# A change to a kernel

A Trainium2 kernel in raw Bass. Each change is traced through the code before it is run; then its result is given, and at the end why.

## The inputs

From the reference program:

~~~python
kernel_name = 'mk_adaln_ffn_d2_seqx_r4_42fb34'
~~~

The reference program's inputs, by name, type and shape:

~~~text
x: float32 [4, 512, 512]
fside_BxSxS_0: float32 [4, 512, 512]
cond_512: float32 [4, 128]
L0_cond_w: float32 [512]
L0_cond_u: float32 [512]
L0_ffn_W: float32 [512, 512]
L0_ffn_gate_w: float32 [8, 512]
L0_ffn_A: float32 [8, 16, 512]
L0_ffn_B: float32 [8, 512, 16]
L1_cond_w: float32 [512]
L1_cond_u: float32 [512]
L1_ffn_router_w: float32 [512, 8]
L1_ffn_Wa: float32 [8, 512, 128]
L1_ffn_Wb: float32 [8, 128, 512]
~~~

## The kernel

This version passes the check below. Parts that the changes do not touch are left out, as marked.

~~~python
from contextlib import ExitStack
from math import log
import concourse.bass as bass
from concourse import mybir
F32 = mybir.dt.float32
F32R = mybir.dt.float32r
U32 = mybir.dt.uint32
ALU = mybir.AluOpType
ACT = mybir.ActivationFunctionType
AX = mybir.AxisListType
P = 128
B, T, C = 4, 512, 512
CT = C // P
TT = T // P
NE = 8
RANK0 = 16
ALPHA = 16.0
CLAMP = 30.0
DEN_MIN = 1e-8
X_MIN = -43.0
LN_TINY = 2.0 ** -63
NORM_MIN = 1e-12
SS_SCALE = 2.0 ** 20
SMALL = 10
def build(nc, xT, kT, cond, wu_dram, w_ffn0, gate0, lora_a, lora_b, router1, wa1, wb1, out,
          comb_dram):
    with ExitStack() as ctx:
        def sb(name, shape, dt=F32):
            return ctx.enter_context(nc.sbuf_tensor(name, shape, dt))
        def sem(name):
            return ctx.enter_context(nc.semaphore(name))
# ... lines 32 to 34 left out
        cond1 = sb("cond1", [P, CT, T])
        cond1_hi = sb("cond1_hi", [P, CT, T], F32R)
        cond1_lo = sb("cond1_lo", [P, CT, T], F32R)
        wffn = sb("wffn", [P, CT, C])
        wgate = sb("wgate", [P, CT, NE])
        wrouter = sb("wrouter", [P, CT, NE])
# ... lines 41 to 54 left out
        comb = sb("comb", [P, 4, T])
# ... lines 56 to 58 left out
        ident = sb("ident", [P, P])
# ... lines 60 to 79 left out
        cw = sb("cw", [P, TT, NE])
        rn = sb("rn", [P, TT])
        acc = ctx.enter_context(nc.psum_tensor("acc", [P, 4, T], F32))
        hb = ctx.enter_context(nc.psum_tensor("hb", [P, 3, T], F32))
        mis = ctx.enter_context(nc.psum_tensor("mis", [P, T], F32))
        lgp = [mis[:, 0:32].rearrange("p (t e) -> p t e", t=TT), mis[:, 32:64].rearrange("p (t e) -> p t e", t=TT)]
        ssp = mis[:, 64:64 + TT]
        HALF, QUARTER = NE * C // 2, NE * C // 4
        stage = {(w, h): x_sb[:, i * HALF:(i + 1) * HALF] for w, h, i in ((0, 0, 1), (1, 0, 2), (0, 1, 3), (1, 1, 2))}
        QUARTERS = [(0, 0), (0, 1), (1, 0), (1, 1), (0, 2), (0, 3), (1, 2), (1, 3)]
        cond_bc = comb[:, 0, :]
        x_in, c_in, wu_in, wf_in, wg_in = sem("x_in"), sem("c_in"), sem("wu_in"), sem("wf_in"), sem("wg_in")
        raw_in = {(w, h): sem(f"raw_in{w}{h}") for w in range(2) for h in range(2)}
        k_in = [sem(f"k_in{i}") for i in range(CT)]
        comb_in = [sem(f"comb_in{i}") for i in range(4)]
        comb_out, y_out = sem("comb_out"), sem("y_out")
        consts_done, setup_v, setup_a, decay_done = (sem(n) for n in ("consts_done", "setup_v", "setup_a", "decay_done"))
        kc_done, fwd_done, bwd_done, den_done, ratio_done = (sem(n) for n in ("kc_done", "fwd_done", "bwd_done", "den_done", "ratio_done"))
        exp_done, scaled_done, lnd_done, y_done = (sem(n) for n in ("exp_done", "scaled_done", "lnd_done", "y_done"))
        ekv_done, g_done, num_done = sem("ekv_done"), sem("g_done"), sem("num_done")
        xc_done, sig_exp, sig_ln, sig_done = (sem(n) for n in ("xc_done", "sig_exp", "sig_ln", "sig_done"))
        cond_done = [sem("cond0_done"), sem("cond1_done")]
        squared, sq_added = sem("squared"), sem("sq_added")
        logits_done, small, edl_done, cw_done = sem("logits_done"), sem("small"), sem("edl_done"), sem("cw_done")
        lnss_done, ssmax_done, rn_done = sem("lnss_done"), sem("ssmax_done"), sem("rn_done")
        lorah_done, cond0_used, wrep_done, wrep_evac, lorah_used = sem("lorah_done"), sem("cond0_used"), sem("wrep_done"), sem("wrep_evac"), sem("lorah_used")
        ffn0_done, acc_read, ct_done, ct_evac = sem("ffn0_done"), sem("acc_read"), sem("ct_done"), sem("ct_evac")
        h_done, hs_done, hi_done, lo_done, exp_out_done = (sem(n) for n in ("h_done", "hs_done", "hi_done", "lo_done", "exp_out_done"))
        ffn1_done = sem("ffn1_done")
        c1hi_done, c1lo_done = sem("c1hi_done"), sem("c1lo_done")
# ... lines 110 to 112 left out
        GROUPS = [(0, 0), (0, 1), (1, 0), (2, 0), (1, 1), (3, 0), (2, 1), (3, 1)]
        WKV = [(0, 0), (0, 1), (1, 0), (1, 1), (2, 0), (3, 0), (2, 1), (3, 1)]
        APART = [(0, 1), (1, 1)]
        RUNS = [WKV[0:5], WKV[5:7], WKV[7:8]]
        def group(b, l):
            return GROUPS.index((b, l))
        def s_of(b, l, ct):
            return WKV.index((b, l)) * CT + ct
        def sig_of(b, l, ct):
            return group(b, l) * CT + ct
        def acc_count(b, l, o):
            return group(b, l) * CT + o + 1
        def acc_before(b, l, o):
            return acc_count(b, l, o) - CT
        def x_tile(b, ct):
            return x_sb[:, (b * CT + ct) * T:(b * CT + ct + 1) * T]
        def col(t, b, l, ct):
            return t[:, b * 8 + l * 4 + ct:b * 8 + l * 4 + ct + 1]
        TILES = [[(b, l, ct) for b, l in run for ct in range(CT)] for run in RUNS]
        def tile_at(run, n):
            return TILES[run][n] if 0 <= n < len(TILES[run]) else None
        def sig_apart(tile):
            return tile[:2] in APART
        def weights_lo(engine, E, n):
            which, c = QUARTERS[n]
            engine.wait_ge(whi_done, n + 1)
            hi, lo = ((wa_hi, wa_lo), (wb_hi, wb_lo))[which]
            how = ("p e k r -> p (e k r)", "p e o -> p (e o)")[which]
            part = slice(c * QUARTER, (c + 1) * QUARTER)
            raw = stage[which, c // 2][:, c % 2 * QUARTER:(c % 2 + 1) * QUARTER]
            E.tensor_tensor(lo[:].rearrange(how)[:, part], raw,
                            hi[:].rearrange(how)[:, part].bitcast(F32), ALU.subtract).then_inc(wlo_done[n // 4], 1)
        @block.sync
        def _(sp):
            sp.dma_start(cond_bc, cond.partition_broadcast(P)).then_inc(c_in, 16)
            sp.dma_start(wu[:], wu_dram).then_inc(wu_in, 16)
            for ct in range(CT):
                sp.dma_start(k_sb[:, ct, :], kT[0, ct]).then_inc(k_in[ct], 16)
# ... lines 151 to 153 left out
            sp.dma_start(wffn[:], w_ffn0).then_inc(wf_in, 16)
            sp.dma_start(wlora_b[:], lora_b).then_inc(wf_in, 16)
            sp.dma_start(wrouter[:], router1).then_inc(wf_in, 16)
            sp.dma_start(stage[0, 0], wa1[:, 0:HALF]).then_inc(raw_in[0, 0], 16)
            sp.dma_start(stage[1, 0], wb1[:, 0:HALF]).then_inc(raw_in[1, 0], 16)
            sp.dma_start(stage[0, 1], wa1[:, HALF:]).then_inc(raw_in[0, 1], 16)
            def x_load(b):
                sp.wait_ge(x_in, 16 * b)
                sp.dma_start(x_sb[:, b * CT * T:(b + 1) * CT * T], xT[b]).then_inc(x_in, 16)
            def k_load(b, l, *cts):
                for ct in cts:
                    sp.wait_ge(num_done, s_of(b, l, ct) - 3)
                    sp.dma_start(k_sb[:, ct, :], kT[b, ct]).then_inc(k_in[ct], 16)
            def comb_store(f):
                sp.wait_ge(ct_evac, f + 1)
                sp.dma_start(comb_dram, combT).then_inc(comb_out, 16)
                sp.wait_ge(comb_out, f * 16 + 16)
            def comb_load(f, *experts):
                for e in experts:
                    if e >= 4:
                        sp.wait_ge(hs_done, f * 8 + e - 3)
                    elif f > 0:
                        sp.wait_ge(acc_read, acc_count(f - 1, 1, 0))
                    sp.dma_start(comb[:, e % 4, :], comb_dram[e, :].partition_broadcast(P)).then_inc(comb_in[e % 4], 16)
            def store(f):
                for o in range(CT):
                    sp.wait_ge(acc_read, acc_count(f, 1, o))
                    sp.dma_start(out[f, :, o, :], x_tile(f, o)).then_inc(y_out, 16)
            k_load(0, 1, 0, 1, 2, 3)
            sp.wait_ge(wlo_done[0], 2)
            x_load(1)
            k_load(1, 0, 0, 1)
            sp.wait_ge(wlo_done[0], 4)
            sp.dma_start(stage[1, 1], wb1[:, HALF:]).then_inc(raw_in[1, 1], 16)
            k_load(1, 0, 2, 3)
            k_load(1, 1, 0, 1)
            comb_store(0)
            comb_load(0, 0, 1, 2, 3)
            k_load(1, 1, 2, 3)
            comb_load(0, 4, 5)
            sp.wait_ge(wlo_done[1], 4)
            x_load(2)
            x_load(3)
            comb_load(0, 6, 7)
            k_load(2, 0, 0, 1, 2, 3)
            store(0)
# ... lines 200 to 218 left out
        def _(dve):
            V = nc.vector
# ... lines 221 to 247 left out
            def forward(tile):
                b, l, ct = tile
                d = col(dec, b, l, ct).broadcast_to([P, T])
                dve.wait_ge(ekv_done, s_of(b, l, ct) + 1)
                for f in (fd, fn):
                    V.tensor_tensor_scan(f[:, ct, :], d, f[:, ct, :], 0.0, ALU.mult, ALU.add).then_inc(fwd_done, 1)
# ... lines 254 to 264 left out
            def ratio(tile):
                b, l, ct = tile
                s = s_of(b, l, ct)
                dve.wait_ge(y_done, s + 1)
                dve.wait_ge(num_done, s + 1)
                if l == 1 and b > 0:
                    dve.wait_ge(c1lo_done, b * 4 + ct - 3)
                    dve.wait_ge(logits_done, group(b - 1, 1) + 1)
                dst = cond1[:, ct, :] if l else fn[:, ct, :]
                V.scalar_tensor_tensor(dst, fd[:, ct, :], 1.0 / DEN_MIN, fn[:, ct, :], ALU.min, ALU.mult).then_inc(ratio_done, 1)
            def cut_x(tile):
                b, l, ct = tile
                if l == 0:
                    dve.wait_ge(x_in, b * 16 + 16)
                else:
                    dve.wait_ge(acc_read, acc_count(b, 0, ct))
                s = sig_of(b, l, ct)
                if s >= 2:
                    pb, pl = GROUPS[(s - 2) // CT]
                    dve.wait_ge(cond_done[pl], pb * CT + (s - 2) % CT + 1)
                V.tensor_scalar(sig[:, ct % 2, :], x_tile(b, ct), X_MIN, None, ALU.max).then_inc(xc_done, 1)
            def condition1(b, ct):
                dve.wait_ge(sig_done, sig_of(b, 1, ct) + 1)
                dve.wait_ge(ratio_done, s_of(b, 1, ct) + 1)
                V.tensor_tensor(cond1[:, ct, :], cond1[:, ct, :], sig[:, ct % 2, :], ALU.mult).then_inc(cond_done[1], 1)
            def top2(b, l):
                z = group(b, l)
                n0 = z * SMALL
                def sync_to(n):
                    dve.wait_ge(small, n0 + n)
                dve.wait_ge(logits_done, z + 1)
                if l == 0:
                    V.tensor_copy(lg[:], lgp[0]).then_inc(small, 1)
                else:
                    dve.wait_ge(lnss_done, b + 1)
                    V.tensor_scalar(rn[:], rn[:], log(NORM_MIN ** 2 * SS_SCALE), None, ALU.max).then_inc(ssmax_done, 1)
                    dve.wait_ge(rn_done, b + 1)
                    V.tensor_tensor(lg[:], lgp[1], rn[:].unsqueeze(2).broadcast_to([P, TT, NE]), ALU.mult).then_inc(small, 1)
                sync_to(1)
                for t in range(TT):
                    last = V.max(mx[:, t, :], lg[:, t, :])
                last.then_inc(small, 1)
                sync_to(2)
                V.tensor_tensor(dlt[:], mx[:, :, 1], mx[:, :, 0], ALU.subtract).then_inc(small, 1)
                for t in range(TT):
                    last = V.max_index(mi[:, t, :], mx[:, t, :], lg[:, t, :])
                last.then_inc(small, 1)
                sync_to(4)
                V.tensor_copy(idxf[:], mi[:, :, 0:2]).then_inc(small, 1)
                dve.wait_ge(edl_done, z + 1)
                V.tensor_scalar(den2[:], edl[:], 1.0, None, ALU.add).then_inc(small, 1)
                sync_to(5)
                dve.wait_ge(consts_done, 3 + NE)
                V.tensor_tensor(oh[:], iota[:], idxf[:].unsqueeze(3).broadcast_to([P, TT, 2, NE]), ALU.is_equal).then_inc(small, 1)
                sync_to(6)
                V.reciprocal(rec2[:], den2[:]).then_inc(small, 1)
                sync_to(8)
                gain = ALPHA if l == 0 else 1.0
                V.tensor_scalar(wp[:, :, 0], rec2[:], gain, None, ALU.mult)
                V.scalar_tensor_tensor(wp[:, :, 1], edl[:], gain, rec2[:], ALU.mult, ALU.mult).then_inc(small, 1)
                sync_to(9)
                V.tensor_tensor(oh[:], oh[:], wp[:].unsqueeze(3).broadcast_to([P, TT, 2, NE]), ALU.mult).then_inc(small, 1)
                sync_to(10)
                if l == 0:
                    wide = (oh[:, :, j, :].unsqueeze(3).broadcast_to([P, TT, NE, RANK0]) for j in range(2))
                    V.tensor_tensor(lora_h[:].rearrange("p (t e r) -> p t e r", t=TT, e=NE), *wide, ALU.add).then_inc(cw_done, 1)
                else:
                    V.tensor_tensor(cw[:], oh[:, :, 0, :], oh[:, :, 1, :], ALU.add).then_inc(cw_done, 1)
            def weigh_lora(b):
                dve.wait_ge(lorah_done, b * 4 + 4)
                dve.wait_ge(wrep_evac, b + 1)
                V.tensor_tensor(lora_h[:], hb[:, 0, :], lora_h[:], ALU.mult).then_inc(lorah_used, 1)
            def residual0(b):
                for o in range(CT):
                    dve.wait_ge(ffn0_done, b * 4 + (o + 1))
                    V.tensor_tensor(x_tile(b, o), acc[:, o, :], x_tile(b, o), ALU.add).then_inc(acc_read, 1)
            def weigh(f, e):
                n = f * 8 + e
                dve.wait_ge(h_done, n + 1)
                dve.wait_ge(comb_in[e % 4], f * 32 + e // 4 * 16 + 16)
                if e >= 2:
                    dve.wait_ge(lo_done, n - 1)
                elif f > 0:
                    dve.wait_ge(acc_read, acc_count(f - 1, 1, 0))
                V.tensor_tensor(hs[:, e % 2, :], hb[:, (e + 2) % 3, :], comb[:, e % 4, :], ALU.mult).then_inc(hs_done, 1)
            def residual1(f):
                for o in range(CT):
                    dve.wait_ge(ffn1_done, f * 4 + (o + 1))
                    V.tensor_tensor(x_tile(f, o), acc[:, o, :], x_tile(f, o), ALU.add).then_inc(acc_read, 1)
            def tick_ahead(n, run):
                to_cut, to_scan = (tile_at(run, n + i) for i in (1, 0))
                if to_cut:
                    cut(to_cut)
                if to_scan:
                    forward(to_scan)
            def tick_back(n, run):
                to_return, to_divide = (tile_at(run, n + i) for i in (-1, -2))
                if to_return:
                    if not sig_apart(to_return):
                        cut_x(to_return)
                    backward(to_return)
                if to_divide and to_divide != (0, 1, CT - 1):
                    ratio(to_divide)
                    if to_divide[1] == 1 and not sig_apart(to_divide):
                        condition1(to_divide[0], to_divide[2])
            def tick(n, run):
                tick_ahead(n, run)
                tick_back(n, run)
            def ticks(run, first, end):
                for n in range(first, end):
                    tick(n, run)
            def late_condition(b):
                for o in range(CT):
                    dve.wait_ge(ffn0_done, b * 4 + (o + 1))
                    V.tensor_tensor(x_tile(b, o), acc[:, o, :], x_tile(b, o), ALU.add).then_inc(acc_read, 1)
                    if o >= 2:
                        condition1(b, o - 2)
                    cut_x((b, 1, o))
                condition1(b, 2)
                if b == 0:
                    ratio((0, 1, CT - 1))
                condition1(b, 3)
            ticks(0, -1, 8)
            top2(0, 0)
            tick_ahead(8, 0)
            weigh_lora(0)
            tick_back(8, 0)
            late_condition(0)
            ticks(0, 9, 10)
            top2(0, 1)
            ticks(0, 10, 11)
            weights_lo(dve, V, 4)
            weigh(0, 0)
            weigh(0, 1)
            for n in range(11, 17):
                tick_ahead(n, 0)
                weigh(0, n - 9)
                tick_back(n, 0)
                if n - 6 < len(QUARTERS):
# ... lines 404 to 409 left out
            weigh_lora(1)
            ticks(0, 20, 22)
            late_condition(1)
            ticks(1, -1, 1)
            top2(2, 0)
            ticks(1, 1, 2)
            top2(1, 1)
            weigh_lora(2)
            ticks(1, 2, 3)
            residual0(2)
            weigh(1, 0)
            weigh(1, 1)
            for n in range(2, 8):
                tick_ahead(n + 1, 1)
                weigh(1, n)
                tick_back(n + 1, 1)
            tick(9, 1)
            residual1(1)
            ticks(2, -1, 1)
            top2(3, 0)
            top2(2, 1)
            weigh_lora(3)
            residual0(3)
            weigh(2, 0)
            weigh(2, 1)
            for n in range(1, 6):
                tick_ahead(n, 2)
                weigh(2, n + 1)
                tick_back(n, 2)
            weigh(2, 7)
            residual1(2)
            top2(3, 1)
            for e in range(NE):
                weigh(3, e)
            residual1(3)
        @block.scalar
        def _(act):
            A = nc.scalar.activation
            nc.scalar.preload_act_table_set("natural_log_exp_and_others")
            act.wait_ge(wu_in, 16)
            A(wu[:, 0], wu[:, 0], ACT.Exp).then_inc(setup_a, 1)
            act.wait_ge(setup_a, 1)
            A(wu[:, 0], wu[:, 0], ACT.Exp, scale=-1.0).then_inc(setup_a, 1)
            act.wait_ge(setup_v, 1)
            A(tf[:], tf[:], ACT.Exp, scale=-1.0).then_inc(setup_a, 1)
            def exps(tile):
                b, l, ct = tile
                for n, buf in enumerate((fd, eu)):
                    act.wait_ge(kc_done, s_of(b, l, ct) * 2 + (n + 1))
                    A(buf[:, ct, :], buf[:, ct, :], ACT.Exp).then_inc(exp_done, 1)
            def scale(tile):
                b, l, ct = tile
                for n, f in enumerate((fd, fn)):
                    act.wait_ge(fwd_done, s_of(b, l, ct) * 2 + (n + 1))
                    A(f[:, ct, 0:T - 1], f[:, ct, 0:T - 1], ACT.Copy, scale=col(omd2, b, l, ct)).then_inc(scaled_done, 1)
            def log_den(tile):
                b, l, ct = tile
                act.wait_ge(den_done, s_of(b, l, ct) + 1)
                A(fd[:, ct, :], fd[:, ct, :], ACT.Ln, bias=lntiny[:, 0:1]).then_inc(lnd_done, 1)
            def inverse_den(tile):
                b, l, ct = tile
                act.wait_ge(lnd_done, s_of(b, l, ct) + 1)
                A(fd[:, ct, :], fd[:, ct, :], ACT.Exp, scale=-1.0).then_inc(y_done, 1)
            def sigmoid(tile, step):
                b, l, ct = tile
                s, buf = sig_of(b, l, ct), sig[:, ct % 2, :]
                if step == 0:
                    act.wait_ge(xc_done, s + 1)
                    A(buf, buf, ACT.Exp, scale=-1.0).then_inc(sig_exp, 1)
                elif step == 1:
                    act.wait_ge(sig_exp, s + 1)
                    A(buf, buf, ACT.Ln, bias=1.0).then_inc(sig_ln, 1)
                else:
                    act.wait_ge(sig_ln, s + 1)
                    A(buf, buf, ACT.Exp, scale=-1.0, bias=ln_gain[:, b:b + 1]).then_inc(sig_done, 1)
            def tick_ahead(n, run):
                to_cut, to_scan = (tile_at(run, n + i) for i in (1, 0))
                if to_cut:
                    exps(to_cut)
                if to_scan:
                    scale(to_scan)
            def tick_back(n, run):
                to_return = tile_at(run, n - 1)
                if to_return is None:
                    return
                with_sig = not sig_apart(to_return)
                if with_sig:
                    sigmoid(to_return, 0)
                    sigmoid(to_return, 1)
                log_den(to_return)
                if with_sig:
                    sigmoid(to_return, 2)
                inverse_den(to_return)
            def tick(n, run):
                tick_ahead(n, run)
                tick_back(n, run)
            def ticks(run, first, end):
                for n in range(first, end):
                    tick(n, run)
            def edl_step(b, l):
                act.wait_ge(small, group(b, l) * SMALL + 3)
                A(edl[:], dlt[:], ACT.Exp).then_inc(edl_done, 1)
            def split_hi(f, ct):
                if f > 0:
                    act.wait_ge(h_done, f * 8)
                act.wait_ge(cond_done[1], f * 4 + ct + 1)
                A(cond1_hi[:, ct, :], cond1[:, ct, :], ACT.Copy).then_inc(c1hi_done, 1)
            def hi_part(f, e):
                n = f * 8 + e
                act.wait_ge(hs_done, n + 1)
                if e >= 2:
                    act.wait_ge(exp_out_done, f * 7 + e - 1)
                elif f > 0:
                    act.wait_ge(acc_read, acc_count(f - 1, 1, 0))
                A(hs_hi[:, e % 2, :], hs[:, e % 2, :], ACT.Copy).then_inc(hi_done, 1)
            def gates1(b):
                act.wait_ge(logits_done, group(b, 1) + 1)
                A(rn[:], ssp, ACT.Ln, scale=SS_SCALE, bias=lntiny[:, 0:1]).then_inc(lnss_done, 1)
                act.wait_ge(ssmax_done, b + 1)
                A(rn[:], rn[:], ACT.Exp, scale=-0.5, bias=lntiny[:, 1:2]).then_inc(rn_done, 1)
                edl_step(b, 1)
            def evac_combT(f):
                act.wait_ge(ct_done, f + 1)
                A(combT, hb[0:NE, 1, :], ACT.Copy).then_inc(ct_evac, 1)
            def weights_hi(n):
                which, c = QUARTERS[n]
                act.wait_ge(raw_in[which, c // 2], 16)
                hi = (wa_hi[:].rearrange("p e k r -> p (e k r)"), wb_hi[:].rearrange("p e o -> p (e o)"))[which]
                raw = stage[which, c // 2][:, c % 2 * QUARTER:(c % 2 + 1) * QUARTER]
                A(hi[:, c * QUARTER:(c + 1) * QUARTER], raw, ACT.Copy).then_inc(whi_done, 1)
            def square(b, ct):
                act.wait_ge(cond_done[1], b * 4 + ct + 1)
                if ct == 0:
                    if b > 0:
                        act.wait_ge(comb_out, b * 16)
                    A(ss[:], cond1[:, ct, :], ACT.Square).then_inc(squared, 1)
                    return
                if ct > 1:
                    act.wait_ge(sq_added, b * 3 + (ct - 1))
                A(sq[:], cond1[:, ct, :], ACT.Square).then_inc(squared, 1)
            act.wait_ge(setup_v, 7)
            A(ln_gain[:], ln_gain[:], ACT.Ln).then_inc(setup_a, 1)
            act.wait_ge(setup_a, 4)
            act.wait_ge(decay_done, 1)
            def wrep_to_sbuf(b):
                act.wait_ge(wrep_done, b + 1)
                A(lora_h[:], hb[:, 1, :], ACT.Copy).then_inc(wrep_evac, 1)
            def late_sigmoids(b):
                for ct in (0, 2):
                    for step in range(3):
                        sigmoid((b, 1, ct), step)
                        sigmoid((b, 1, ct + 1), step)
            for n in range(-1, 9):
                tick(n, 0)
                if n == 7:
                    edl_step(0, 0)
                    wrep_to_sbuf(0)
                if n % 2 == 1 and n > 0:
                    weights_hi(n // 2)
            late_sigmoids(0)
            for ct in range(CT):
                square(0, ct)
                split_hi(0, ct)
            ticks(0, 9, 10)
            gates1(0)
            ticks(0, 10, 11)
            evac_combT(0)
            weights_hi(4)
            hi_part(0, 0)
            hi_part(0, 1)
            for n in range(11, 17):
                if n - 6 < len(QUARTERS):
                    weights_hi(n - 6)
                tick_ahead(n, 0)
                hi_part(0, n - 9)
                tick_back(n, 0)
            ticks(0, 17, 19)
            edl_step(1, 0)
            ticks(0, 19, 20)
            wrep_to_sbuf(1)
            ticks(0, 20, 22)
            late_sigmoids(1)
            for ct in range(CT):
                square(1, ct)
            tick(-1, 1)
            for ct in range(CT):
                split_hi(1, ct)
            tick(0, 1)
            edl_step(2, 0)
            tick(1, 1)
            gates1(1)
            wrep_to_sbuf(2)
            tick(2, 1)
            evac_combT(1)
            hi_part(1, 0)
            hi_part(1, 1)
            for n in range(2, 8):
                tick_ahead(n + 1, 1)
                hi_part(1, n)
                tick_back(n + 1, 1)
                if n >= 5:
# ... lines 611 to 624 left out
                tick_ahead(n, 2)
                hi_part(2, n + 1)
                tick_back(n, 2)
                if n >= 2:
                    square(3, n - 2)
            hi_part(2, 7)
            for ct in range(CT):
                split_hi(3, ct)
            gates1(3)
            evac_combT(3)
            for e in range(NE):
                hi_part(3, e)
        @block.gpsimd
        def _(pool):
            G = nc.gpsimd
            G.memset(ident[:], 0.0).then_inc(consts_done, 1)
            pool.wait_ge(consts_done, 1)
            G.affine_select(out=ident[:], in_=ident[:], compare_op=ALU.not_equal, fill=1.0, base=0,
                            pattern=[[-1, P]], channel_multiplier=1).then_inc(consts_done, 1)
# ... lines 644 to 646 left out
            def ekv_step(tile):
                b, l, ct = tile
                s = s_of(b, l, ct)
                if s >= CT and WKV[s // CT - 1][1] == 0:
                    pool.wait_ge(cond_done[0], WKV[s // CT - 1][0] * CT + ct + 1)
                pool.wait_ge(exp_done, s * 2 + 1)
                G.tensor_tensor(fn[:, ct, :], fd[:, ct, :], k_sb[:, ct, :], ALU.mult).then_inc(ekv_done, 1)
# ... lines 654 to 656 left out
            def numerator(tile):
                b, l, ct = tile
                s = s_of(b, l, ct)
                pool.wait_ge(g_done, s + 1)
                pool.wait_ge(bwd_done, s * 2 + 2)
                G.tensor_tensor(fn[:, ct, :], fn[:, ct, :], k_sb[:, ct, :], ALU.add).then_inc(num_done, 1)
            def condition0(b, ct):
                pool.wait_ge(sig_done, sig_of(b, 0, ct) + 1)
                pool.wait_ge(ratio_done, s_of(b, 0, ct) + 1)
                if b > 0:
                    pool.wait_ge(cond0_used, b * 4 + ct - 3)
                G.tensor_tensor(cond0[:, ct, :], fn[:, ct, :], sig[:, ct % 2, :], ALU.mult).then_inc(cond_done[0], 1)
            def tick_ahead(n, run):
                to_cut = tile_at(run, n + 1)
                if to_cut:
                    ekv_step(to_cut)
            def tick_back(n, run):
                to_return, to_divide = (tile_at(run, n + i) for i in (-1, -2))
                if to_return:
                    numerator(to_return)
                if to_divide and to_divide[1] == 0:
                    condition0(to_divide[0], to_divide[2])
            def tick(n, run):
                tick_ahead(n, run)
                tick_back(n, run)
            def ticks(run, first, end):
                for n in range(first, end):
                    tick(n, run)
            def split_lo(f, ct):
                pool.wait_ge(c1hi_done, f * 4 + (ct + 1))
                G.tensor_tensor(cond1_lo[:, ct, :], cond1[:, ct, :], cond1_hi[:, ct, :].bitcast(F32), ALU.subtract).then_inc(c1lo_done, 1)
            def lo_part(f, e):
                n = f * 8 + e
                pool.wait_ge(hi_done, n + 1)
                G.tensor_tensor(hs_lo[:, e % 2, :], hs[:, e % 2, :], hs_hi[:, e % 2, :].bitcast(F32), ALU.subtract).then_inc(lo_done, 1)
            def add_square(b, ct):
                pool.wait_ge(squared, b * 4 + ct + 1)
                if ct > 1:
                    pool.wait_ge(sq_added, b * 3 + (ct - 1))
                G.tensor_tensor(ss[:], ss[:], sq[:], ALU.add).then_inc(sq_added, 1)
            for n in range(-1, 9):
                tick(n, 0)
                if n % 2 == 1 and n > 0:
                    weights_lo(pool, nc.gpsimd, n // 2)
            for ct in range(CT):
                if ct > 0:
                    add_square(0, ct)
                split_lo(0, ct)
            ticks(0, 9, 11)
            lo_part(0, 0)
            lo_part(0, 1)
            for n in range(11, 17):
                tick_ahead(n, 0)
                lo_part(0, n - 9)
                tick_back(n, 0)
            ticks(0, 17, 22)
            for ct in range(1, CT):
                add_square(1, ct)
            for n in (-1, 0):
                tick(n, 1)
                split_lo(1, 2 * n + 2)
                split_lo(1, 2 * n + 3)
            ticks(1, 1, 3)
            lo_part(1, 0)
            lo_part(1, 1)
            for n in range(2, 8):
                tick_ahead(n + 1, 1)
                lo_part(1, n)
                tick_back(n + 1, 1)
                if n >= 6:
                    add_square(2, n - 5)
            tick(9, 1)
            add_square(2, 3)
            for n in (-1, 0):
                tick(n, 2)
                split_lo(2, 2 * n + 2)
                split_lo(2, 2 * n + 3)
            lo_part(2, 0)
            lo_part(2, 1)
            for n in range(1, 6):
                tick_ahead(n, 2)
                lo_part(2, n + 1)
                tick_back(n, 2)
                if n >= 3:
                    add_square(3, n - 2)
            lo_part(2, 7)
            for ct in range(CT):
                split_lo(3, ct)
            for e in range(NE):
                lo_part(3, e)
        @block.tensor
        def _(pe):
            MM = nc.tensor.matmul
            pe.wait_ge(wf_in, 16 * 5)
            pe.wait_ge(consts_done, 3 + NE)
            def router1_step(b):
                if b in (1, 2):
                    pe.wait_ge(small, group(b + 1, 0) * SMALL + 1)
                pe.wait_ge(cond_done[1], b * 4 + 4)
                for t in range(TT):
                    for k in range(CT):
                        MM(lgp[1][:, t, :], cond1[:, k, t * P:(t + 1) * P], wrouter[:, k, :], start=k == 0, stop=k == CT - 1)
                pe.wait_ge(sq_added, b * 3 + 3)
                for t in range(TT):
                    mm = MM(ssp[:, t:t + 1], ss[:, t * P:(t + 1) * P], ones[:, 0:1], start=True, stop=True)
                mm.then_inc(logits_done, 1)
            def lora_in(b, k):
                MM(hb[:, 0, :], wlora_a[:, k, :], cond0[:, k, :], start=k == 0, stop=k == CT - 1).then_inc(lorah_done, 1)
            def gate0_logits(b, t, k, start):
                mm = MM(lgp[0][:, t, :], cond0[:, k, t * P:(t + 1) * P], wgate[:, k, :], start=start, stop=k == CT - 1,
                        skip_group_check=True)
                if t == TT - 1 and k == CT - 1:
                    mm.then_inc(logits_done, 1)
            def ffn0_tile(b, k, gates):
                for o in range(CT):
                    gates(o)
                    if k == 0 and b > 0:
                        pe.wait_ge(acc_read, acc_before(b, 0, o))
                    mm = MM(acc[:, o, :], wffn[:, k, o * P:(o + 1) * P], cond0[:, k, :], start=k == 0, stop=False)
                mm.then_inc(cond0_used, 1)
            def ffn0_arriving(b):
                for k in range(CT):
                    pe.wait_ge(cond_done[0], b * 4 + k + 1)
                    lora_in(b, k)
                    ffn0_tile(b, k, lambda t: gate0_logits(b, t, k, k == 0 and t == 0))
            def ffn0_gates_first(b):
                pe.wait_ge(cond_done[0], b * 4 + 4)
                for k in range(CT):
                    lora_in(b, k)
                def gates(t):
                    for k in range(CT):
                        gate0_logits(b, t, k, k == 0)
                ffn0_tile(b, 0, gates)
            def lora_weights(b):
                pe.wait_ge(cw_done, group(b, 0) + 1)
                for t in range(TT):
                    mm = MM(hb[:, 1, t * P:(t + 1) * P], lora_h[:, t * P:(t + 1) * P], ident[:], start=True, stop=True)
                mm.then_inc(wrep_done, 1)
            def lora_out(b):
                pe.wait_ge(lorah_used, b + 1)
                for o in range(CT):
                    MM(acc[:, o, :], wlora_b[:, o * P:(o + 1) * P], lora_h[:], start=False, stop=True).then_inc(ffn0_done, 1)
            def turn_comb(f):
                pe.wait_ge(cw_done, group(f, 1) + 1)
                if f in (1, 2):
                    pe.wait_ge(wrep_evac, f + 2)
                for t in range(TT):
                    mm = MM(hb[0:NE, 1, t * P:(t + 1) * P], cw[:, t, :], ident[:], start=True, stop=True)
                mm.then_inc(ct_done, 1)
            def wait_split(which, c):
                n = QUARTERS.index((which, c))
                pe.wait_ge(wlo_done[n // 4], n % 4 + 1)
            def hidden(f, e):
                if e == 2:
                    pe.wait_ge(ct_evac, f + 1)
                if f == 0:
                    wait_split(0, e // 2)
                n = 0
                for k in range(CT):
                    for w, c in ((wa_hi, cond1_hi), (wa_hi, cond1_lo), (wa_lo, cond1_hi)):
                        mm = MM(hb[:, (e + 2) % 3, :], w[:, e, k, :], c[:, k, :], start=n == 0, stop=n == 3 * CT - 1)
                        n += 1
                mm.then_inc(h_done, 1)
            def expert_out(f, e):
                pe.wait_ge(lo_done, f * 8 + (e + 1))
                if f == 0:
                    wait_split(1, e // 2)
                for o in range(CT):
                    if e == 0:
                        pe.wait_ge(acc_read, acc_before(f, 1, o))
                    for n, (w, h) in enumerate(((wb_hi, hs_hi), (wb_hi, hs_lo), (wb_lo, hs_hi))):
                        mm = MM(acc[:, o, :], w[:, e, o * P:(o + 1) * P], h[:, e % 2, :], start=e == 0 and n == 0,
                                stop=e == NE - 1 and n == 2)
                    if e == NE - 1:
                        mm.then_inc(ffn1_done, 1)
                if e < NE - 1:
                    mm.then_inc(exp_out_done, 1)
            def ffn1_first(f):
                pe.wait_ge(c1lo_done, f * 4 + 4)
                hidden(f, 0)
            def ffn1_rest(f):
                hidden(f, 1)
                for e in range(NE):
                    if e + 2 < NE:
                        hidden(f, e + 2)
                    expert_out(f, e)
            def no_gates(t):
                pass
            ffn0_arriving(0)
            lora_weights(0)
            lora_out(0)
            router1_step(0)
            ffn1_first(0)
            turn_comb(0)
            ffn1_rest(0)
            ffn0_gates_first(1)
            for k in (1, 2):
                ffn0_tile(1, k, no_gates)
            lora_weights(1)
            ffn0_tile(1, 3, no_gates)
            lora_out(1)
            for b in (2, 3):
                ffn0_gates_first(b)
                ffn0_tile(b, 1, no_gates)
                router1_step(b - 1)
                ffn0_tile(b, 2, no_gates)
                lora_weights(b)
                ffn0_tile(b, 3, no_gates)
                turn_comb(b - 1)
                lora_out(b)
                ffn1_first(b - 1)
                ffn1_rest(b - 1)
            router1_step(3)
            ffn1_first(3)
            turn_comb(3)
            ffn1_rest(3)
_SHAPES = {
    "xT": (B, P, CT, T), "kT": (B, CT, P, T), "cond": (1, B * P), "wu": (P, 2, 2, CT), "w_ffn0": (P, CT, C),
    "gate0": (P, CT, NE), "lora_a": (P, CT, P), "lora_b": (P, C), "router1": (P, CT, NE),
    "wa1": (P, NE * CT * P), "wb1": (P, NE * C),
}
def kernel(x, fside_BxSxS_0, cond_512, L0_cond_w, L0_cond_u, L0_ffn_W, L0_ffn_gate_w, L0_ffn_A, L0_ffn_B,
# ... lines 879 to 882 left out
    def rows(w):
        return np.asarray(w).reshape(CT, P, -1).transpose(1, 0, 2)
# ... lines 885 to 901 left out
    for name, shape in _SHAPES.items():
        arrays[name + "_dram"] = np.ascontiguousarray(data[name])
        args.append(nc.dram_tensor(name + "_dram", shape, F32, kind="ExternalInput").ap())
    out = nc.dram_tensor("out_dram", (B, P, CT, T), F32, kind="ExternalOutput").ap()
    scratch = nc.dram_tensor("comb_dram", (NE, T), F32).ap()
# ... lines 907 to 911 left out
~~~

## The check

Each version is built for the chip and then run in the instruction-level simulator with its race detector on. The run must end, and the outputs must be finite and agree with the reference within bounds. A version can fail by a data race, a semaphore race, a deadlock, NaN or inf, wrong values, a read of memory that it has not written, or a refusal by the build. The simulator fills memory that was never written with NaN and refuses most reads of bytes that still belong to an earlier tile.

## Change 1, to the kernel above

~~~diff
--- before.py
+++ after.py
@@ -92,6 +92,7 @@
         raw_in = {(w, h): sem(f"raw_in{w}{h}") for w in range(2) for h in range(2)}
         k_in = [sem(f"k_in{i}") for i in range(CT)]
         comb_in = [sem(f"comb_in{i}") for i in range(4)]
+        comb_spread, comb_copied = sem("comb_spread"), sem("comb_copied")
         comb_out, y_out = sem("comb_out"), sem("y_out")
         consts_done, setup_v, setup_a, decay_done = (sem(n) for n in ("consts_done", "setup_v", "setup_a", "decay_done"))
         kc_done, fwd_done, bwd_done, den_done, ratio_done = (sem(n) for n in ("kc_done", "fwd_done", "bwd_done", "den_done", "ratio_done"))
@@ -128,6 +129,10 @@
             return x_sb[:, (b * CT + ct) * T:(b * CT + ct + 1) * T]
         def col(t, b, l, ct):
             return t[:, b * 8 + l * 4 + ct:b * 8 + l * 4 + ct + 1]
+        SPREAD = 2
+        COMB_LOADS = [(f, e) for f in range(B) for e in range(NE) if f > 0 or e >= SPREAD]
+        def comb_count(f, e):
+            return 16 * sum(n % 4 == e % 4 for _, n in COMB_LOADS[:COMB_LOADS.index((f, e)) + 1])
         TILES = [[(b, l, ct) for b, l in run for ct in range(CT)] for run in RUNS]
         def tile_at(run, n):
             return TILES[run][n] if 0 <= n < len(TILES[run]) else None
@@ -170,10 +175,8 @@
                 sp.wait_ge(comb_out, f * 16 + 16)
             def comb_load(f, *experts):
                 for e in experts:
-                    if e >= 4:
+                    if (f, e) in COMB_LOADS[4:]:
                         sp.wait_ge(hs_done, f * 8 + e - 3)
-                    elif f > 0:
-                        sp.wait_ge(acc_read, acc_count(f - 1, 1, 0))
                     sp.dma_start(comb[:, e % 4, :], comb_dram[e, :].partition_broadcast(P)).then_inc(comb_in[e % 4], 16)
             def store(f):
                 for o in range(CT):
@@ -188,9 +191,8 @@
             k_load(1, 0, 2, 3)
             k_load(1, 1, 0, 1)
             comb_store(0)
-            comb_load(0, 0, 1, 2, 3)
+            comb_load(0, 2, 3, 4, 5)
             k_load(1, 1, 2, 3)
-            comb_load(0, 4, 5)
             sp.wait_ge(wlo_done[1], 4)
             x_load(2)
             x_load(3)
@@ -338,10 +340,16 @@
                 for o in range(CT):
                     dve.wait_ge(ffn0_done, b * 4 + (o + 1))
                     V.tensor_tensor(x_tile(b, o), acc[:, o, :], x_tile(b, o), ALU.add).then_inc(acc_read, 1)
+            def split_lo(f, ct):
+                dve.wait_ge(c1hi_done, f * 4 + (ct + 1))
+                V.tensor_tensor(cond1_lo[:, ct, :], cond1[:, ct, :], cond1_hi[:, ct, :].bitcast(F32), ALU.subtract).then_inc(c1lo_done, 1)
             def weigh(f, e):
                 n = f * 8 + e
                 dve.wait_ge(h_done, n + 1)
-                dve.wait_ge(comb_in[e % 4], f * 32 + e // 4 * 16 + 16)
+                if (f, e) in COMB_LOADS:
+                    dve.wait_ge(comb_in[e % 4], comb_count(f, e))
+                else:
+                    dve.wait_ge(comb_copied, e + 1)
                 if e >= 2:
                     dve.wait_ge(lo_done, n - 1)
                 elif f > 0:
@@ -374,27 +382,40 @@
                 for n in range(first, end):
                     tick(n, run)
             def late_condition(b):
-                for o in range(CT):
+                def end_ffn0(o):
                     dve.wait_ge(ffn0_done, b * 4 + (o + 1))
                     V.tensor_tensor(x_tile(b, o), acc[:, o, :], x_tile(b, o), ALU.add).then_inc(acc_read, 1)
-                    if o >= 2:
-                        condition1(b, o - 2)
-                    cut_x((b, 1, o))
-                condition1(b, 2)
+                end_ffn0(0)
+                cut_x((b, 1, 0))
+                end_ffn0(1)
+                cut_x((b, 1, 1))
+                end_ffn0(2)
+                end_ffn0(3)
+                condition1(b, 0)
+                cut_x((b, 1, 2))
+                condition1(b, 1)
+                cut_x((b, 1, 3))
                 if b == 0:
                     ratio((0, 1, CT - 1))
+                split_lo(b, 0)
+                split_lo(b, 1)
+                condition1(b, 2)
                 condition1(b, 3)
-            ticks(0, -1, 8)
+                split_lo(b, 2)
+                split_lo(b, 3)
+            ticks(0, -1, 7)
             top2(0, 0)
-            tick_ahead(8, 0)
+            ticks(0, 7, 8)
             weigh_lora(0)
-            tick_back(8, 0)
+            ticks(0, 8, 9)
             late_condition(0)
-            ticks(0, 9, 10)
+            tick_ahead(9, 0)
             top2(0, 1)
-            ticks(0, 10, 11)
+            tick_back(9, 0)
+            tick_ahead(10, 0)
+            weigh(0, 0)
+            tick_back(10, 0)
             weights_lo(dve, V, 4)
-            weigh(0, 0)
             weigh(0, 1)
             for n in range(11, 17):
                 tick_ahead(n, 0)
@@ -413,8 +434,8 @@
             ticks(1, -1, 1)
             top2(2, 0)
             ticks(1, 1, 2)
+            weigh_lora(2)
             top2(1, 1)
-            weigh_lora(2)
             ticks(1, 2, 3)
             residual0(2)
             weigh(1, 0)
@@ -425,7 +446,10 @@
                 tick_back(n + 1, 1)
             tick(9, 1)
             residual1(1)
-            ticks(2, -1, 1)
+            tick(-1, 2)
+            for ct in range(CT):
+                split_lo(2, ct)
+            tick(0, 2)
             top2(3, 0)
             top2(2, 1)
             weigh_lora(3)
@@ -437,8 +461,10 @@
                 weigh(2, n + 1)
                 tick_back(n, 2)
             weigh(2, 7)
+            top2(3, 1)
+            for ct in range(CT):
+                split_lo(3, ct)
             residual1(2)
-            top2(3, 1)
             for e in range(NE):
                 weigh(3, e)
             residual1(3)
@@ -528,6 +554,10 @@
                 act.wait_ge(ssmax_done, b + 1)
                 A(rn[:], rn[:], ACT.Exp, scale=-0.5, bias=lntiny[:, 1:2]).then_inc(rn_done, 1)
                 edl_step(b, 1)
+            def copy_spread_comb():
+                for e in range(SPREAD):
+                    act.wait_ge(comb_spread, e + 1)
+                    A(comb[:, e, :], acc[:, 2 + e, :], ACT.Copy).then_inc(comb_copied, 1)
             def evac_combT(f):
                 act.wait_ge(ct_done, f + 1)
                 A(combT, hb[0:NE, 1, :], ACT.Copy).then_inc(ct_evac, 1)
@@ -559,23 +589,32 @@
                     for step in range(3):
                         sigmoid((b, 1, ct), step)
                         sigmoid((b, 1, ct + 1), step)
+                    if ct == 0:
+                        square(b, 0)
+                        split_hi(b, 0)
+                split_hi(b, 1)
+                square(b, 1)
+                for ct in (2, 3):
+                    square(b, ct)
+                    split_hi(b, ct)
             for n in range(-1, 9):
                 tick(n, 0)
+                if n == 6:
+                    edl_step(0, 0)
                 if n == 7:
-                    edl_step(0, 0)
                     wrep_to_sbuf(0)
-                if n % 2 == 1 and n > 0:
-                    weights_hi(n // 2)
+                if n % 2 == 0 and n > 0:
+                    weights_hi(n // 2 - 1)
             late_sigmoids(0)
-            for ct in range(CT):
-                square(0, ct)
-                split_hi(0, ct)
-            ticks(0, 9, 10)
+            tick_ahead(9, 0)
             gates1(0)
-            ticks(0, 10, 11)
+            tick_back(9, 0)
+            copy_spread_comb()
             evac_combT(0)
+            tick_ahead(10, 0)
+            hi_part(0, 0)
+            tick_back(10, 0)
             weights_hi(4)
-            hi_part(0, 0)
             hi_part(0, 1)
             for n in range(11, 17):
                 if n - 6 < len(QUARTERS):
@@ -589,18 +628,14 @@
             wrep_to_sbuf(1)
             ticks(0, 20, 22)
             late_sigmoids(1)
-            for ct in range(CT):
-                square(1, ct)
-            tick(-1, 1)
-            for ct in range(CT):
-                split_hi(1, ct)
-            tick(0, 1)
+            ticks(1, -1, 1)
             edl_step(2, 0)
             tick(1, 1)
+            wrep_to_sbuf(2)
             gates1(1)
-            wrep_to_sbuf(2)
-            tick(2, 1)
+            tick_ahead(2, 1)
             evac_combT(1)
+            tick_back(2, 1)
             hi_part(1, 0)
             hi_part(1, 1)
             for n in range(2, 8):
@@ -628,9 +663,9 @@
                 if n >= 2:
                     square(3, n - 2)
             hi_part(2, 7)
+            gates1(3)
             for ct in range(CT):
                 split_hi(3, ct)
-            gates1(3)
             evac_combT(3)
             for e in range(NE):
                 hi_part(3, e)
@@ -682,9 +717,6 @@
             def ticks(run, first, end):
                 for n in range(first, end):
                     tick(n, run)
-            def split_lo(f, ct):
-                pool.wait_ge(c1hi_done, f * 4 + (ct + 1))
-                G.tensor_tensor(cond1_lo[:, ct, :], cond1[:, ct, :], cond1_hi[:, ct, :].bitcast(F32), ALU.subtract).then_inc(c1lo_done, 1)
             def lo_part(f, e):
                 n = f * 8 + e
                 pool.wait_ge(hi_done, n + 1)
@@ -696,14 +728,14 @@
                 G.tensor_tensor(ss[:], ss[:], sq[:], ALU.add).then_inc(sq_added, 1)
             for n in range(-1, 9):
                 tick(n, 0)
-                if n % 2 == 1 and n > 0:
-                    weights_lo(pool, nc.gpsimd, n // 2)
-            for ct in range(CT):
-                if ct > 0:
-                    add_square(0, ct)
-                split_lo(0, ct)
-            ticks(0, 9, 11)
+                if n % 2 == 0 and n > 0:
+                    weights_lo(pool, nc.gpsimd, n // 2 - 1)
+            for ct in range(1, CT):
+                add_square(0, ct)
+            ticks(0, 9, 10)
+            tick_ahead(10, 0)
             lo_part(0, 0)
+            tick_back(10, 0)
             lo_part(0, 1)
             for n in range(11, 17):
                 tick_ahead(n, 0)
@@ -712,11 +744,7 @@
             ticks(0, 17, 22)
             for ct in range(1, CT):
                 add_square(1, ct)
-            for n in (-1, 0):
-                tick(n, 1)
-                split_lo(1, 2 * n + 2)
-                split_lo(1, 2 * n + 3)
-            ticks(1, 1, 3)
+            ticks(1, -1, 3)
             lo_part(1, 0)
             lo_part(1, 1)
             for n in range(2, 8):
@@ -727,10 +755,7 @@
                     add_square(2, n - 5)
             tick(9, 1)
             add_square(2, 3)
-            for n in (-1, 0):
-                tick(n, 2)
-                split_lo(2, 2 * n + 2)
-                split_lo(2, 2 * n + 3)
+            ticks(2, -1, 1)
             lo_part(2, 0)
             lo_part(2, 1)
             for n in range(1, 6):
@@ -740,8 +765,6 @@
                 if n >= 3:
                     add_square(3, n - 2)
             lo_part(2, 7)
-            for ct in range(CT):
-                split_lo(3, ct)
             for e in range(NE):
                 lo_part(3, e)
         @block.tensor
@@ -752,10 +775,11 @@
             def router1_step(b):
                 if b in (1, 2):
                     pe.wait_ge(small, group(b + 1, 0) * SMALL + 1)
-                pe.wait_ge(cond_done[1], b * 4 + 4)
-                for t in range(TT):
-                    for k in range(CT):
-                        MM(lgp[1][:, t, :], cond1[:, k, t * P:(t + 1) * P], wrouter[:, k, :], start=k == 0, stop=k == CT - 1)
+                for k in range(CT):
+                    pe.wait_ge(cond_done[1], b * 4 + k + 1)
+                    for t in range(TT):
+                        MM(lgp[1][:, t, :], cond1[:, k, t * P:(t + 1) * P], wrouter[:, k, :],
+                           start=k == 0 and t == 0, stop=k == CT - 1, skip_group_check=True)
                 pe.wait_ge(sq_added, b * 3 + 3)
                 for t in range(TT):
                     mm = MM(ssp[:, t:t + 1], ss[:, t * P:(t + 1) * P], ones[:, 0:1], start=True, stop=True)
@@ -774,11 +798,15 @@
                         pe.wait_ge(acc_read, acc_before(b, 0, o))
                     mm = MM(acc[:, o, :], wffn[:, k, o * P:(o + 1) * P], cond0[:, k, :], start=k == 0, stop=False)
                 mm.then_inc(cond0_used, 1)
+            def no_gates(t):
+                pass
             def ffn0_arriving(b):
                 for k in range(CT):
                     pe.wait_ge(cond_done[0], b * 4 + k + 1)
+                    for t in range(TT):
+                        gate0_logits(b, t, k, k == 0 and t == 0)
                     lora_in(b, k)
-                    ffn0_tile(b, k, lambda t: gate0_logits(b, t, k, k == 0 and t == 0))
+                    ffn0_tile(b, k, no_gates)
             def ffn0_gates_first(b):
                 pe.wait_ge(cond_done[0], b * 4 + 4)
                 for k in range(CT):
@@ -803,6 +831,13 @@
                 for t in range(TT):
                     mm = MM(hb[0:NE, 1, t * P:(t + 1) * P], cw[:, t, :], ident[:], start=True, stop=True)
                 mm.then_inc(ct_done, 1)
+            def spread_comb():
+                pe.wait_ge(cw_done, group(0, 1) + 1)
+                for e in range(SPREAD):
+                    for t in range(TT):
+                        mm = MM(acc[:, 2 + e, t * P:(t + 1) * P], cw[:, t, e:e + 1].broadcast_to([P, P]), ident[:],
+                                start=True, stop=True)
+                    mm.then_inc(comb_spread, 1)
             def wait_split(which, c):
                 n = QUARTERS.index((which, c))
                 pe.wait_ge(wlo_done[n // 4], n % 4 + 1)
@@ -824,6 +859,8 @@
                 for o in range(CT):
                     if e == 0:
                         pe.wait_ge(acc_read, acc_before(f, 1, o))
+                        if f == 0 and o == 2:
+                            pe.wait_ge(comb_copied, SPREAD)
                     for n, (w, h) in enumerate(((wb_hi, hs_hi), (wb_hi, hs_lo), (wb_lo, hs_hi))):
                         mm = MM(acc[:, o, :], w[:, e, o * P:(o + 1) * P], h[:, e % 2, :], start=e == 0 and n == 0,
                                 stop=e == NE - 1 and n == 2)
@@ -839,14 +876,17 @@
                 for e in range(NE):
                     if e + 2 < NE:
                         hidden(f, e + 2)
+                    if f == 2 and e == 6:
+                        router1_step(3)
+                    if f == 2 and e == 7:
+                        turn_comb(3)
                     expert_out(f, e)
-            def no_gates(t):
-                pass
             ffn0_arriving(0)
             lora_weights(0)
             lora_out(0)
             router1_step(0)
             ffn1_first(0)
+            spread_comb()
             turn_comb(0)
             ffn1_rest(0)
             ffn0_gates_first(1)
@@ -855,20 +895,27 @@
             lora_weights(1)
             ffn0_tile(1, 3, no_gates)
             lora_out(1)
-            for b in (2, 3):
-                ffn0_gates_first(b)
-                ffn0_tile(b, 1, no_gates)
-                router1_step(b - 1)
-                ffn0_tile(b, 2, no_gates)
-                lora_weights(b)
-                ffn0_tile(b, 3, no_gates)
-                turn_comb(b - 1)
-                lora_out(b)
-                ffn1_first(b - 1)
-                ffn1_rest(b - 1)
-            router1_step(3)
+            ffn0_gates_first(2)
+            for k in (1, 2):
+                ffn0_tile(2, k, no_gates)
+            lora_weights(2)
+            ffn0_tile(2, 3, no_gates)
+            router1_step(1)
+            lora_out(2)
+            ffn1_first(1)
+            turn_comb(1)
+            ffn1_rest(1)
+            ffn0_gates_first(3)
+            ffn0_tile(3, 1, no_gates)
+            router1_step(2)
+            ffn0_tile(3, 2, no_gates)
+            lora_weights(3)
+            ffn0_tile(3, 3, no_gates)
+            turn_comb(2)
+            lora_out(3)
+            ffn1_first(2)
+            ffn1_rest(2)
             ffn1_first(3)
-            turn_comb(3)
             ffn1_rest(3)
 _SHAPES = {
     "xT": (B, P, CT, T), "kT": (B, CT, P, T), "cond": (1, B * P), "wu": (P, 2, 2, CT), "w_ffn0": (P, CT, C),
~~~

### Trace

1. Hunks in order.
   - New semaphores `comb_spread`, `comb_copied`.
   - `SPREAD = 2`, `COMB_LOADS`, `comb_count`: bookkeeping for `comb_in`.
   - SP `comb_load`: the wait rule changes, and the f=0 loads become 2, 3, 4, 5 in one call, then 6, 7.
   - `split_lo` moves from Pool to DVE (`cond1_lo`, `c1lo_done`).
   - `weigh` waits `comb_count`, or `comb_copied` for (0,0) and (0,1).
   - `late_condition`, the tick order, `weigh_lora(2)` and `top2(3,1)` are reordered on DVE.
   - ACT: `copy_spread_comb` (acc banks 2, 3 to comb slots 0, 1), new order of squares, hi parts, `edl_step`, `weights_hi` and gates.
   - Pool: `weights_lo` on even ticks, `lo_part(0, 0)` between the halves of tick 10.
   - PE: `router1_step` becomes k-outer with one start; gates precede lora; `spread_comb` is added; `comb_copied` gates `expert_out(0,0)` at o=2; `router1_step(3)` and `turn_comb(3)` move into `ffn1_rest(2)`; the b loop is unrolled.

2. `router1_step` accumulation in bank `mis`. Does `start=k == 0 and t == 0` lose a column group? The first matmul clears the bank's bits, so t=1..3 at k=0 meet clear bits and overwrite, and k=1..3 add. The Trainium skill (PSUM page) gives this as a working idiom for groups on disjoint columns. The `ssp` starts come after all of these adds. No other `mis` group is open: `gate0_logits` groups end with k=3 before any router step. This closes.

3. `mis` readers against the new PE order. `logits_done` order on PE is gate 0, router 0, gate 1, gate 2, router 1, gate 3, router 2, router 3, which gives 1..8 and equals `GROUPS`. Gate 3 writes after `turn_comb(1)`, which waits `cw_done` 5, so `top2(1,1)` has read `lgp[1]`. Router 3 comes after `turn_comb(2)`, `cw_done` 7. Router 1 waits `small` 31 and router 2 waits `small` 51, each the copy out of `lgp[0]`.

4. Does DVE `split_lo` in `late_condition(0)` deadlock against ACT? DVE: end 0, cut_x 0, end 1, cut_x 1, end 2, end 3, condition1 0 (`sig_done` 5), cut_x 2 (`cond_done[1]` 1), condition1 1, cut_x 3, ratio, then `split_lo(0,0)` on `c1hi_done` 1. ACT: sigmoids 0 and 1, square 0, `split_hi` 0, sigmoids 2 and 3 (`xc_done` 7, 8, already given), `split_hi` 1. Both then proceed: condition1 2 and 3 need `sig_done` 7, 8. Squares 2 and 3 need `sq_added` 1 and 2 from Pool, which is past tick 8. No cycle. For b=1, `split_hi` waits `h_done` 8; `hi_part(0,7)` and `lo_part(0,7)` come earlier on their queues, so the PE reaches it.

5. Overwriting cond1 in `ratio` of b+1. It waits `c1lo_done` (hence `split_hi` of that ct) and `logits_done`, whose router step followed all squares through `sq_added`. The swapped pair `split_hi(b, 1)`, `square(b, 1)` stays covered.

6. `spread_comb` operands. lhsT is `cw[:, t, e:e+1].broadcast_to([P, P])`, K=128, M=128, and rhs is `ident`. Output row m, column n is cw[n,t,e], the same on every partition, as the slot needs. Each output is 128 fp32 columns inside bank 2+e. Who last read those banks? `end_ffn0(2)` and `end_ffn0(3)` on DVE, which precede `top2(0,1)`, whose `cw_done` 2 the PE awaits. Expert 0 writes banks 2 and 3 only after `comb_copied` 2. Of the `acc` banks, the ACT read of bank 2 overlaps at most a PE write to bank 3. Operands and bank order hold.

7. ACT, DVE and Pool around ticks 9 and 10. DVE does tick_ahead 9, `top2(0,1)`, tick_back 9, tick_ahead 10, `weigh(0,0)`, tick_back 10, `weights_lo` 4, `weigh(0,1)`. ACT does tick_ahead 9, gates, tick_back 9, spread copies, `evac_combT(0)`, tick_ahead 10, `hi_part(0,0)`, tick_back 10, `weights_hi(4)`, `hi_part(0,1)`. Pool does tick 9, tick_ahead 10, `lo_part(0,0)`, tick_back 10, `lo_part(0,1)`. Each wait is fed by an earlier item on the other queue, so there is no hang in the printed lines.

8. `comb_in` counts. (0,2), (0,3), (0,4), (0,5) give 16 on slots 2, 3, 0, 1; (0,6) and (0,7) give 32 on slots 2, 3. (1,0) gives 32 on slot 0, and the next load of that slot waits for its reader. The arithmetic agrees with the issue order.

9. Slot reuse in `comb_load`. The wait is now `if (f, e) in COMB_LOADS[4:]: sp.wait_ge(hs_done, f * 8 + e - 3)`. `COMB_LOADS[:4]` is (0,2), (0,3), (0,4), (0,5), so loads 4 and 5 carry no wait. Their slots are `e % 4` = 0 and 1, the slots that `A(comb[:, e, :], acc[:, 2 + e, :], ACT.Copy)` fills and `weigh(0,0)`, `weigh(0,1)` read. Removed were the `hs_done` 1 and 2 waits for these loads. Does another edge replace them?
   - ACT write against DMA write: SP's `comb_store(0)` waits `ct_evac` 1, and `evac_combT(0)` follows the copies on ACT. Ordered.
   - `weigh(0,0)` against load 4: before `comb_store(0)`, SP runs `k_load(1, 1, 0, 1)`, whose second item waits `num_done` s_of(1,1,1) − 3 = 13 − 3 = 10. The tenth numerator is tile 9, in Pool tick_back 10, after `lo_part(0, 0)`, which waits `hi_done` 1, which waits `hs_done` 1. Slot 0 is protected by that chain.
   - `weigh(0,1)` against load 5: this needs something implying `hs_done` 2. SP has awaited `num_done` 10, `wlo_done[0]` 4, `ct_evac` 1 and `comb_out` 16. Numerator 9 waits `bwd_done` of tile 9, issued by DVE in tick_back 10, before `weights_lo(dve, V, 4)` and `weigh(0, 1)`. `lo_part(0,1)` is after tick_back 10 on Pool, and `hi_part(0,1)` is after `evac_combT(0)` on ACT. None implies `hs_done` 2.

10. Following slot 1. SP may issue the broadcast of comb_dram row 5 into `comb[:, 1, :]` as soon as loads 2, 3 and 4 are issued. `weigh(0,1)` reads the same bytes, waiting only on `h_done` 2, `comb_copied` 2 and earlier waits. `comb_copied` proves the copy landed, not that the DMA has not. DVE may still be in `weights_lo`, itself waiting on `whi_done` 5. The read and the DMA write have no edge in either direction. If the DMA came first, expert 1 would get expert 5's weights; in either order the pair is unordered.

11. Remaining places. f≥1 loads wait `hs_done` f·8+e−3: (1,0) waits 5, the `weigh(0,4)` read of slot 0; (1,1) waits 6. These hold. `turn_comb(3)` writes hb bank 1, last used by hidden(2,5), whose reader is behind `lo_done` 22 awaited in `expert_out(2,5)`. `top2(3,1)` before `residual1(2)` needs router 3 at e=6, which needs no acc read, so no cycle. `split_lo(3)` waits `c1hi_done`, whose `h_done` 24 came before.

12. Weighing. The one fault found is the unguarded load of expert 5 into comb slot 1 against `weigh(0,1)`. It is a missing order on every schedule, though values may come out right when DVE is quick. Slot 0 is saved only by the `num_done` chain. The forecast is a data race on `comb[:, 1, :]` between the SP DMA and the DVE read.

Verdict before the run: it fails with a data race (chance of passing: 9 in 100).

### Result

The version failed with a data race.

~~~text
RaceCondition: Single-core race (core 0)
WRITE(comb) without proper synchronization with prior op READ(comb) which is DVE instruction #161, but this WRITE is only synchronized with DVE instructions through #157. The current op is SDMA packets on HWDGE queue of SP (qSPDynamicHW) engines 0,1,2,3,4,5,6,7,8,9,10,11,12,13,14,15 (#31 on engine 0).
Prior Instruction I-558 : DVE TensorTensor wait:S[comb_copied]>=2 out=[dt.float32@hs_set+512:[[1024, 128], [1, 512]]] in=[dt.float32@hb_set:[[1536, 128], [1, 512]], dt.float32@comb_set+512:[[2048, 128], [1, 512]]] op=AluOpType.mult  update:S[hs_done]++1
Current Instruction I-98 :  SP DMACopy out=[dt.float32@comb_set+512:[[2048, 128], [1, 512]]] in=[dt.float32@comb_dram_set+2560:[[0, 128], [1, 512]]] queue=qSPDynamicHW mode=Copy oob_is_err=True cce_op=AluOpType.bypass single_packet=False ant_dge_precooked=True  update:S[comb_in1]+=16
~~~

## Trying a fix

Steps 9 and 10 found it. READ I-558, DVE #161, is `weigh(0,1)`: it waits `comb_copied` 2 and reads `comb_set+512`, slot 1. WRITE I-98 takes `comb_dram_set+2560`, row 5. SP knows DVE only through #157. Load 5 needs `hs_done` 2; `COMB_LOADS[4:]` exempts it.

~~~diff
--- before.py
+++ after.py
@@ -176,5 +176,5 @@
             def comb_load(f, *experts):
                 for e in experts:
-                    if (f, e) in COMB_LOADS[4:]:
+                    if (f, e) in COMB_LOADS[SPREAD:]:
                         sp.wait_ge(hs_done, f * 8 + e - 3)
                     sp.dma_start(comb[:, e % 4, :], comb_dram[e, :].partition_broadcast(P)).then_inc(comb_in[e % 4], 16)
~~~

Only loads 2 and 3 stay exempt, since their slots have no earlier expert. Loads 4 and 5 wait `hs_done` 1 and 2, the reads of slots 0 and 1. The risk is a hang, because SP now stops before `k_load(1, 1, 2, 3)`; `weigh(0, 1)` precedes DVE tick 11 and needs neither those loads nor load 2, so none follows. Left-out lines or a fault behind this first one remain possible, though the printed waits look sound. Chance of passing: 84 in 100.

The patched version passed the check.

The run confirms that the missing order was `hs_done` 2 before expert 5's load; the patched version was not run on a chip. The patch cures the fault. Load 4's wait repeats an order that `num_done` 10 gave. `k_load(1, 1, 2, 3)` is held by no new order: its first wait, `num_done` 11, already lies behind `lo_part(0, 1)`. No other printed place needs the same mend.

## Why change 1 failed

The rule: a DMA that refills a slot needs an edge, direct or through a chain of waits, from a compute engine's last read of the old contents, not only from the write that filled it. The message shows it, and two pages of the Trainium skill support it: "Trainium Architecture — The Big Picture" has the engines run in parallel and synchronize only through semaphores, and "DMA: Bandwidth & Descriptors" has any wait of a DMA happen on the issuing sequencer, here SP. Before the change, `if e >= 4` gave this load `hs_done` 2, and `k_load(1, 1, 2, 3)` stood in front of it with `num_done` 11 and 12, which also follow `lo_part(0, 1)` on Pool. A chip would be harmed too if the DMA landed before or during the read, since expert 1 would be weighted by expert 5's row; not run.

The trace in hindsight. The forecast of a failure by data race was right. Step 9 decided it by testing the two slots separately: the `num_done` chain covers slot 0 and nothing covers slot 1. Step 10 named the pair that the message reports. The message does not settle the later places in steps 3, 4, 7 and 11; the patched version keeps those lines and passes, which does so for the simulator. Step 9 leans on `bwd_done`, whose incrementing `backward` is left out, only for the point that no edge reaches `hs_done` 2.

To carry over. When a buffer slot's first filling moves from a DMA to another engine, recheck every reuse wait that was skipped by position in the load list: a first load may now be a second writer. Test each slot separately, since an unrelated wait may cover one and miss the next.
